# A change to a kernel

A Trainium2 kernel in raw Bass. Each change is traced through the code before it is run; then its result is given, and at the end why.

## The inputs

From the reference program:

~~~python
kernel_name = 'mk_seq_preln_d2_jaxref_r4_1a75cc'
~~~

The reference program's inputs, by name, type and shape:

~~~text
L0_attn_x: float32 [2, 1024, 1024]
L0_attn_wq: float32 [1024, 1024]
L0_attn_wk: float32 [1024, 256]
L0_attn_wv: float32 [1024, 256]
L0_attn_wo: float32 [1024, 1024]
L0_ffn_W_res: float32 [16, 1024]
L0_ffn_W_pre: float32 [4, 1024]
L0_ffn_W_post: float32 [4, 1024]
L0_ffn_H_res_base: float32 [4, 4]
L0_ffn_H_pre_base: float32 [4]
L0_ffn_H_post_base: float32 [4]
L0_ffn_gate: float32 [1]
L0_ffn_W_branch: float32 [256, 256]
L1_attn_Wq: float32 [1024, 1024]
L1_attn_Wk: float32 [1024, 256]
L1_attn_Wv: float32 [1024, 256]
L1_attn_Wo: float32 [1024, 1024]
L1_ffn_W_base: float32 [1024, 1024]
L1_ffn_b_base: float32 [1024]
L1_ffn_W_gate: float32 [8, 1024]
L1_ffn_W_thr: float32 [1024]
L1_ffn_b_thr: float32 [1]
L1_ffn_A_w: float32 [8, 16, 1024]
L1_ffn_B_w: float32 [8, 1024, 16]
~~~

## The kernel

This version passes the check below. Parts that the changes do not touch are left out, as marked.

~~~python
from contextlib import ExitStack, contextmanager
import numpy as np
import concourse.bass as bass
from concourse import mybir
F32 = mybir.dt.float32
F32R = mybir.dt.float32r
BF16 = mybir.dt.bfloat16
ALU = mybir.AluOpType
ACT = mybir.ActivationFunctionType
AX = mybir.AxisListType
P = 128
B, S, D = 2, 1024, 1024
T = B * S
NT = T // P
ST_ = S // P
KC = D // P
HD = 32
NG = 8
GH = 4
BANK = 512
# ... lines 21 to 36 left out
def score_uses():
    out = []
    for qt in range(ST_):
        for kc in range(qt // 4 + 1):
            n = min(BANK, (qt + 1) * P - kc * BANK)
            m = BANK // n if BANK % n == 0 else 1
            for h in range(0, GH, m):
# ... lines 44 to 46 left out
SECOND_HALF = [qt for qt, *_ in USES].index(ST_ // 2)
# ... lines 48 to 52 left out
def iteration(full_s=True, proj=True, ahead=False):
    steps = [[("ST", e + 1, 0), ("ST", e + 1, 1), ("PV", e, 0), ("PV", e, 1)] for e in range(NU)]
    steps[-1] = steps[-1][2:]
    after = {step: [] for unit in steps for step in unit}
# ... lines 57 to 81 left out
    if ahead:
        for i in range(ST_):
# ... lines 84 to 86 left out
            after[steps[i + 2][2]] += [("XC", i)] + [("XL", i + NX_AHEAD)] * (i + NX_AHEAD < ST_)
# ... lines 88 to 110 left out
                k += 1
            if n == S_STEPS:
                out.append(("MT", 0))
    assert k == len(USES)
    return out[PIECES:]
S_STEPS = 3 * PIECES - 5
VALUES = (3, 4)
LO_ORDER = (0, 1, 2, 5)
def bank_plan(order, spare=()):
    last, plan, n, held = {}, {}, 0, None
    for step in order:
        what = step[0]
        if what == "P" and step[-1] == 0:
            held = spare[len([k for k in plan if k[0] == "P"]) % len(spare)] if spare else \
                min((0, 1), key=lambda x: last.get(x, -1))
            plan[step[:-1]] = [None, held, last.get(held, -1)]
        if what == "P" and step[-1] == PIECES - 1:
            plan[step[:-1]][0] = n
            last[held], held = n, None
            n += 1
        if what in ("S", "MT", "VT"):
            bank = min((x for x in (0, 1) if x != held), key=lambda x: last.get(x, -1))
            plan[step] = [n, bank, last.get(bank, -1)]
            last[bank] = n
            n += 1
    return plan, n
def attention(nc, sem, layer, x_in, wqkv, cos_in, sin_in, swap, oT_d):
    kT_d = nc.dram_tensor(f"kT_{layer}", (2, B, NG * HD, S), F32, kind="Internal").ap()
    q_d = nc.dram_tensor(f"q_{layer}", (2, 2, P, S), F32, kind="Internal").ap()
    m_d = nc.dram_tensor(f"rowmax_{layer}", (2, GH * ST_, P), F32, kind="Internal").ap()
    scale = 1.0 / float(np.sqrt(np.float32(HD)))
    s = {n: sem(f"a{layer}_{n}") for n in (
        "const", "table", *(f"xf{i}" for i in range(NX_BUF)), *(f"xl{i}" for i in range(NX_AHEAD)), "stats", "pow", "z_ready", "zT_ready", "zT_hi", "zT_evac",
        "wl0", "wl1", "w_hi", "w_ready", "sh_ready", "sh_free", "roped", "q_hi", "q_lo", "v_ready",
        "k_out", "q_out", "qs00", "qs01", "qs10", "qs11", "ks0", "ks1", "mx_ready", "mT_ready", "m_out", "mr0", "mr1", "st_ready",
        "exp_done", "mask_done", "pv_done", "acc_copied", "norm_done", "vg_ready", "os0", "os1",
        "padded", "pool_turn", "dve_turn", "sp_turn", "pe_turn")}
    x_first, x_loaded = [s[f"xf{i}"] for i in range(NX_BUF)], [s[f"xl{i}"] for i in range(NX_AHEAD)]
    w_loaded = (s["wl0"], s["wl1"])
    max_row, o_stored = (s["mr0"], s["mr1"]), (s["os0"], s["os1"])
    stacked, k_stacked = [[s[f"qs{i}{c}"] for c in range(2)] for i in range(2)], (s["ks0"], s["ks1"])
    QS, KS = 3 * 16, 3 * 16
    ZT0, W0, SH0, R0, E0, PV0, AC0, N0, ST0, DMA0 = 4, 2, 1, 4, 2, 2, 2, 1, 2, 16
    pro, body, body6, body7 = prologue(), iteration(), iteration(proj=False), iteration(False, False)
    ahead7 = iteration(False, False, True)
    plan_pro, U_PRO = bank_plan(pro, spare=(2, 3, 4, 5))
    plan = {id(order): bank_plan(order)[0] for order in (body, body6, body7, ahead7)}
    U_IT, U_IT6 = bank_plan(body)[1], bank_plan(body6)[1]
    U_BATCH = U_PRO + 6 * U_IT + U_IT6 + 1
    RB = 20
    with ExitStack() as ctx:
        def sb(name, shape, dt=F32):
            return ctx.enter_context(nc.sbuf_tensor(f"a{layer}_{name}", shape, dt))
        ident = sb("ident", [P, P])
        edge = sb("edge", [P, BANK], BF16)
        ones = sb("ones", [P, HD])
        nhalf = sb("nhalf", [P, 1])
        cos = sb("cos", [P, S])
        sin = sb("sin", [P, S])
        xin = [sb(f"xin{i}", [P, D]) for i in range(2)]
        stat = [sb(f"stat{i}", [P, 2, 6]) for i in range(2)]
        mv = [sb(f"mv{i}", [P, 4]) for i in range(2)]
        xT = [sb(f"xT_{n}", [P, KC, S], F32R) for n in ("hi", "lo")]
        wraw = [sb(f"wraw{i}", [P, KC, P]) for i in range(2)]
        w = [[sb(f"w_{n}{i}", [P, KC, P], F32R) for n in ("hi", "lo")] for i in range(2)]
        rot = [sb(f"rot{i}", [P, BANK]) for i in range(2)]
        swp = [sb(f"swp{i}", [P, BANK]) for i in range(2)]
        stg = [sb(f"stg_{n}", [P, S], F32R) for n in ("hi", "lo")]
        qst = [sb(f"qst{i}", [P, GH, S], F32R) for i in range(2)]
        kst = [sb(f"kst{i}", [P, S], F32R) for i in range(2)]
        vT = sb("vT", [P, S])
        vall = sb("vall", [P, ST_, NG * HD])
        vg = [sb(f"vg{i}", [P, ST_, HD]) for i in range(2)]
        prob = [sb(f"prob{i}", [P, GH, BANK]) for i in range(2)]
        mx = sb("mx", [P, 2, GH * ST_])
        mT = sb("mT", [GH * ST_, P])
        pvs = sb("pvs", [P, BANK])
        dens = sb("dens", [P, BANK])
        oT = [sb(f"oT{i}", [P, BANK]) for i in range(2)]
        pst = ctx.enter_context(nc.psum_tensor(f"a{layer}_pst", [P, 2, 2, BANK], F32))
        psh = ctx.enter_context(nc.psum_tensor(f"a{layer}_psh", [P, 2, BANK], F32))
        ppv = ctx.enter_context(nc.psum_tensor(f"a{layer}_ppv", [P, BANK], F32))
        pden = ctx.enter_context(nc.psum_tensor(f"a{layer}_pden", [P, BANK], F32))
        xbuf = [x[:, :] for x in xin] + [p[:, 2 * i:2 * i + 2, :].rearrange("p h n -> p (h n)")
                                         for p in prob for i in range(2)]
        x_next = [x[:, :] for x in xin] + [vT[:, :], wraw[0][:, :, :].rearrange("p k n -> p (k n)")]
        mx_hq = [mx[:, i, :].rearrange("p (h q) -> p h q", q=ST_) for i in range(2)]
        block = ctx.enter_context(nc.Block())
        def bank(i):
            return psh[:, i, :] if i < 2 else pst[:, (i - 2) // 2, i % 2, :]
        def pst_banks(k, half):
            return pst[:, k % 2, half, :]
        def psh_banks(k, half):
            return psh[:, half, :]
        def batches(eng, batch):
            with eng.Fori(0, B - 1) as b:
                batch(b, False)
            batch(B - 1, True)
        def over_groups(b, eng, group, last):
            u0 = 1 + b * U_BATCH + U_PRO
            with eng.Fori(0, NG // 2 - 1) as j:
                for par in range(2):
                    group(body, b, j * 2 + par, j, par, u0 + (j * 2 + par) * U_IT)
            group(body6, b, NG - 2, NG // 2 - 1, 0, u0 + 6 * U_IT)
            group(body7 if last else ahead7, b, NG - 1, NG // 2 - 1, 1, u0 + 6 * U_IT + U_IT6)
        @block.sync
        def _(sp):
            def load_w(n, chunk, par):
                sp.wait_ge(s["w_ready"], n + 1)
                sp.dma_start(wraw[par][:, :, :], wqkv[chunk]).then_inc(w_loaded[par], 16)
            def store_k(b, p):
                sp.wait_ge(s["q_lo"], b * RB + 2 * p + 2)
                for part in range(2):
                    sp.dma_start(kT_d[part, ds(b, 1), p * P:(p + 1) * P, :].rearrange("o p n -> p (o n)"),
                                 stg[part][:, :].bitcast(F32)).then_inc(s["k_out"], 16)
            def stack_queries(u, par, c):
                cols = slice(c * BANK, (c + 1) * BANK)
                for part in range(2):
                    sp.dma_start(q_d[par, part, :, cols], stg[part][:, cols].bitcast(F32)).then_inc(s["q_out"], 16)
                sp.wait_ge(s["q_out"], (u + 1) * 32)
                for row, part in enumerate((0, 1, 0)):
                    sp.dma_start(qst[par][row * HD:(row + 1) * HD, :, cols].bitcast(F32),
                                 q_d[par, part, :, cols].rearrange("(h p) n -> p h n", p=HD))\
                        .then_inc(stacked[par][c], 16)
            def stack_keys(b, g, par):
                for row, part in enumerate((0, 0, 1)):
                    src = kT_d[part, ds(b, 1), ds(g * HD, HD), :].rearrange("o p n -> p (o n)")
                    sp.dma_start(kst[par][row * HD:(row + 1) * HD, :].bitcast(F32), src).then_inc(k_stacked[par], 16)
            def row_max(b, g, par):
                n = b * NG + g
                sp.wait_ge(s["mT_ready"], n + 1)
                sp.dma_start(m_d[par], mT[:, :]).then_inc(s["m_out"], 16)
                sp.wait_ge(s["m_out"], DMA0 + n * 16 + 16)
                sp.dma_start(qst[par][P - 1:P, :, :].rearrange("o h n -> o (h n)").bitcast(F32),
                             m_d[par].rearrange("a (o n) -> o (a n)", o=1)).then_inc(max_row[par], 16)
            def store_o(b, g, qc):
                sp.wait_ge(s["norm_done"], N0 + (b * NG + g) * 2 + qc + 1)
                sp.dma_start(oT_d[ds(g, 1), :, ds(b * ST_ + qc * 4, 4), :].rearrange("o p t n -> p (o t) n"),
                             oT[qc][:, :].rearrange("p (t n) -> p t n", n=P)).then_inc(o_stored[qc], 16)
            def group(order, b, g, gh, par, u):
                n = b * NG + g
                for what, k, *_ in order:
                    if what == "WL":
                        load_w(b * N_WCHUNK + g + 8, g + 8, par)
                    if what == "RS" and k == 0:
                        sp.wait_ge(s["st_ready"], ST0 + (n * NU + CHUNK_END[0]) * 2 + 2)
                        sp.wait_ge(s["q_lo"], b * RB + 4 + (g + 2) * 2 + 1)
                        stack_queries(b * 2 * NG + (g + 2) * 2, par, 0)
                    if what == "RK":
                        sp.wait_ge(s["st_ready"], ST0 + n * 2 * NU + 2 * NU)
                        sp.sem_inc(s["sp_turn"], 1)
                        stack_keys(b, g + 2, par)
                    if what == "RS" and k == 1:
                        sp.wait_ge(s["q_lo"], b * RB + 4 + (g + 1) * 2 + 2)
                        stack_queries(b * 2 * NG + (g + 1) * 2 + 1, 1 - par, 1)
                    if what == "MT":
# ... lines 267 to 269 left out
                    if what == "XL":
                        if k == 0:
                            sp.wait_ge(s["w_ready"], W0 + (b + 1) * N_WCHUNK + 1)
                            sp.sem_inc(s["sp_turn"], 1)
                        if k >= NX_AHEAD:
                            sp.wait_ge(s["zT_ready"], ZT0 + ((b + 1) * ST_ + k - NX_AHEAD) * 2 + 2)
                            sp.sem_inc(s["sp_turn"], 1)
                        sp.dma_start(x_next[k % NX_AHEAD], x_in[ds((b + 1) * S + k * P, P), :])\
                            .then_inc(x_loaded[k % NX_AHEAD], 16)
            for credited in (s["m_out"], *o_stored):
                sp.sem_inc(credited, DMA0)
            for k in range(ST_):
# ... lines 282 to 289 left out
            def batch(b, last):
                sp.wait_ge(s["zT_ready"], ZT0 + (b + 1) * 2 * ST_)
                sp.sem_inc(s["sp_turn"], 1)
                for p in range(2, 8):
# ... lines 294 to 296 left out
                    if p in (4, 7):
                        g = p // 7
                        sp.wait_ge(s["k_out"], b * 64 + 64)
                        sp.sem_inc(s["sp_turn"], 1)
                        sp.wait_ge(s["st_ready"], ST0 + b * NG * 2 * NU)
                        sp.sem_inc(s["sp_turn"], 1)
                        if g == 1:
                            row_max(b, 0, 0)
                        stack_keys(b, g, g)
                        for c in range(2 - g):
                            sp.wait_ge(s["q_lo"], b * RB + 4 + 2 * g + c + 1)
                            stack_queries(b * 2 * NG + g * 2 + c, g, c)
                over_groups(b, sp, group, last)
            batches(sp, batch)
            for qc in range(NQC):
                sp.wait_ge(o_stored[qc], DMA0 + 16 * B * NG)
            for par in range(2):
                sp.wait_ge(w_loaded[par], 16 * (B * N_WCHUNK // 2 + 1))
        @block.gpsimd
        def _(pool):
            def reciprocal_deviation(tile, k):
                pool.wait_ge(s["stats"], tile + 1)
                pool.tensor_tensor(mv[k % 2][:, 3:4], mv[k % 2][:, 2:3], nhalf[:, :], ALU.pow).then_inc(s["pow"], 1)
            def w_lo(n, par):
                pool.wait_ge(s["w_hi"], n + 1)
                pool.sem_inc(s["pool_turn"], 1)
                pool.tensor_tensor(w[par][1][:, :, :], wraw[par][:, :, :], w[par][0][:, :, :].bitcast(F32),
                                   ALU.subtract).then_inc(s["w_ready"], 1)
            def turn_over(u, c):
                pool.wait_ge(s["sh_free"], SH0 + u + 1)
                pool.sem_inc(s["pool_turn"], 1)
                pool.tensor_tensor(swp[c][:, :], swp[c][:, :], sin[:, c * BANK:(c + 1) * BANK], ALU.mult)
                pool.drain()
                pool.tensor_tensor(rot[c][:, :], rot[c][:, :], swp[c][:, :], ALU.add).then_inc(s["roped"], 1)
            def part_lo(r, c):
                cols = slice(c * BANK, (c + 1) * BANK)
                pool.wait_ge(s["q_hi"], r + 1)
                pool.sem_inc(s["pool_turn"], 1)
                pool.tensor_tensor(stg[1][:, cols], rot[c][:, :], stg[0][:, cols].bitcast(F32), ALU.subtract)\
                    .then_inc(s["q_lo"], 1)
            def copy_v(b, g, par):
                pool.sem_inc(s["pool_turn"], 1)
                pool.tensor_copy(vg[par][:, :, :], vall[:, :, ds(g * HD, HD)]).then_inc(s["vg_ready"], 1)
            def group(order, b, g, gh, par, u):
                n = b * NG + g
                for step in order:
                    what, e, *half = step
                    if what == "P" and step[-1] == PIECES - 1:
                        i, _, _ = plan[id(order)][step[:-1]]
                        turn_over(u + i, 0 if e == "next" else e)
                    if what == "LO":
                        part_lo(b * RB + 4 + (g + 2 - e) * 2 + e, e)
                    if what == "WS":
                        w_lo(b * N_WCHUNK + g + 7, 1 - par)
                    if what == "ST" and half == [1] and e in DIAGONAL:
                        off = unit_offset(e)
                        pool.wait_ge(s["exp_done"], E0 + (n * NU + e) * 2 + 2)
                        pool.sem_inc(s["pool_turn"], 1)
                        blk = prob[e % 2][:, :, off:off + P]
                        pool.affine_select(out=blk, in_=blk, compare_op=ALU.is_ge, fill=0.0, base=0,
                                           pattern=[[0, GH], [1, P]], channel_multiplier=-1)\
                            .then_inc(s["mask_done"], 1)
                    if what == "XS":
                        reciprocal_deviation((b + 1) * ST_ + e, e)
                if order is body:
                    pool.wait_ge(s["pv_done"], PV0 + n * NU + NU)
                    copy_v(b, g + 2, par)
            pool.memset(ident[:, :], 0.0)
            pool.memset(edge[:, :], 0.0)
            pool.memset(ones[:, :], 1.0)
            pool.memset(nhalf[:, :], -0.5)
            pool.drain()
            pool.affine_select(out=ident[:, :], in_=ident[:, :], compare_op=ALU.not_equal, fill=1.0, base=0,
                               pattern=[[-1, P]], channel_multiplier=1)
            pool.affine_select(out=edge[:, BANK - P:], in_=edge[:, BANK - P:], compare_op=ALU.is_ge, fill=MASKED,
                               base=0, pattern=[[-1, P]], channel_multiplier=1)
            pool.drain().then_inc(s["const"], 1)
            pool.drain().then_inc(s["w_ready"], W0)
            pool.drain().then_inc(s["roped"], R0)
            for k in range(ST_):
                reciprocal_deviation(k, k)
                if k == 5:
                    w_lo(0, 0)
            pool.drain()
            for i in range(2):
                pool.memset(kst[i][96:P, :].bitcast(F32), -1.0)
                pool.drain()
                pool.memset(kst[i][96:P - 1, :].bitcast(F32), 0.0)
                pool.drain()
                pool.memset(qst[i][96:P - 1, :, :].bitcast(F32), 0.0)
                pool.drain()
            pool.drain().then_inc(s["padded"], 1)
            pool.wait_ge(s["table"], 32)
            turn_over(0, 0)
            def batch(b, last):
                w_lo(b * N_WCHUNK + 1, 1)
                for step in pro:
                    what, p, *piece = step
                    if what == "P" and piece[1] == PIECES - 1:
                        c = piece[0]
                        i, _, _ = plan_pro[step[:-1]]
                        u = 1 + b * U_BATCH + i
                        if c == 0:
                            w_lo(b * N_WCHUNK + p + 1, (p + 1) % 2)
                        if p in VALUES:
                            pool.wait_ge(s["sh_free"], SH0 + u + 1)
                            pool.sem_inc(s["pool_turn"], 1)
                            pool.drain().then_inc(s["roped"], 1)
                        else:
                            turn_over(u, c)
                        if c == 1 and p not in VALUES:
                            for h in range(2 if p < 5 else 1):
                                part_lo(b * RB + 2 * LO_ORDER.index(p) + h, h)
                    if what == "VT" and p == VALUES[1] and piece == [1]:
                        pool.wait_ge(s["v_ready"], b * 4 + 4)
                        copy_v(b, 0, 0)
                        copy_v(b, 1, 1)
                over_groups(b, pool, group, last)
            batches(pool, batch)
        @block.scalar
        def _(act):
            def w_hi(n, half_n, par):
                act.wait_ge(w_loaded[par], half_n * 16 + 16)
                act.wait_ge(s["roped"], 2 * n + 2)
                act.activation(w[par][0][:, :, :], wraw[par][:, :, :], ACT.Copy).then_inc(s["w_hi"], 1)
            def xT_hi(tile, k, banks):
                for half in range(2):
                    act.wait_ge(s["zT_ready"], ZT0 + tile * 2 + half + 1)
                    act.activation(xT[0][:, 4 * half:4 * half + 4, k * P:(k + 1) * P],
                                   banks(k, half).rearrange("p (k n) -> p k n", n=P), ACT.Copy).then_inc(s["zT_hi"], 1)
            def part_hi(n, c):
                act.wait_ge(s["roped"], R0 + 2 * n + c + 1)
                act.activation(stg[0][:, c * BANK:(c + 1) * BANK], rot[c][:, :], ACT.Copy).then_inc(s["q_hi"], 1)
            def group(order, b, g, gh, par, u):
                n = b * NG + g
                for what, k, *part in order:
                    if what == "ST":
                        off = unit_offset(k)
                        half = part[0]
                        if half == 0:
                            act.wait_ge(s["pv_done"], n * NU + k + 1)
                        act.wait_ge(s["st_ready"], ST0 + (n * NU + k) * 2 + half + 1)
                        act.activation(prob[k % 2][:, 2 * half:2 * half + 2, off:], pst[:, half, :, off:],
                                       ACT.Exp, scale=scale).then_inc(s["exp_done"], 1)
                    if what == "PV" and part == [1] and k in CHUNK_END:
                        q = n * 2 + CHUNK_END.index(k)
                        act.wait_ge(s["pv_done"], PV0 + n * NU + k + 1)
                        act.wait_ge(s["norm_done"], q + 1)
                        act.copy(pvs[:, :], ppv[:, :]).then_inc(s["acc_copied"], 1)
                        act.copy(dens[:, :], pden[:, :]).then_inc(s["acc_copied"], 1)
                    if what == "WS":
                        w_hi(b * N_WCHUNK + g + 7, b * 6 + gh + 3 + par, 1 - par)
                    if what == "XC":
                        xT_hi((b + 1) * ST_ + k, k, psh_banks)
                    if what == "HI" and k == 0:
                        act.wait_ge(stacked[1 - par][0], (b * 4 + gh + par + 1) * QS)
                        part_hi(b * N_WCHUNK + g + 6, 0)
                    if what == "HI" and k == 1:
                        act.wait_ge(stacked[par][1], (b * 4 + gh + 1) * QS)
                        part_hi(b * N_WCHUNK + g + 5, 1)
            act.drain().then_inc(s["exp_done"], E0)
            act.drain().then_inc(s["acc_copied"], AC0)
            for k in range(ST_):
                xT_hi(k, k, pst_banks)
                if k == 1:
                    w_hi(0, 0, 0)
            def batch(b, last):
                for p in range(6):
                    w_hi(b * N_WCHUNK + p + 1, b * 6 + (p + 1) // 2, (p + 1) % 2)
                    if p == 1:
                        act.wait_ge(s["k_out"], b * 64 + 32)
                    if p == 2:
# ... lines 469 to 472 left out
                        for c in range(2 if p < 5 else 1):
                            part_hi(b * N_WCHUNK + p, c)
                over_groups(b, act, group, last)
            batches(act, batch)
        @block.vector
        def _(dve):
            def statistics(buf, k):
                for i in range(2):
                    dve.bn_stats(stat[k % 2][:, i, :], buf[:, i * BANK:(i + 1) * BANK])
                dve.drain()
                dve.bn_aggr(mv[k % 2][:, 0:2], stat[k % 2][:, :, :])
                dve.drain()
                dve.tensor_scalar(mv[k % 2][:, 2:3], mv[k % 2][:, 1:2], LN_EPS, None, ALU.add)\
                    .then_inc(s["stats"], 1)
            def normalise(tile, buf, k):
                dve.wait_ge(s["pow"], tile + 1)
                dve.tensor_scalar(buf, buf, mv[k % 2][:, 0:1], mv[k % 2][:, 3:4], ALU.subtract, ALU.mult)\
                    .then_inc(s["z_ready"], 1)
            def xT_lo(tile, k, banks):
                for half in range(2):
                    dve.wait_ge(s["zT_hi"], tile * 2 + half + 1)
                    at = (slice(None), slice(4 * half, 4 * half + 4), slice(k * P, (k + 1) * P))
                    dve.tensor_tensor(xT[1][at], banks(k, half).rearrange("p (k n) -> p k n", n=P),
                                      xT[0][at].bitcast(F32), ALU.subtract).then_inc(s["zT_evac"], 1)
            def rotate(u, at, c, free, before):
                dve.wait_ge(free, before)
                dve.sem_inc(s["dve_turn"], 1)
                dve.drain()
                dve.wait_ge(s["sh_ready"], u + 1)
                dve.tensor_tensor(rot[c][:, :], bank(at), cos[:, c * BANK:(c + 1) * BANK], ALU.mult)
                dve.stream_shuffle(swp[c][:, :], bank(at), swap).then_inc(s["sh_free"], 1)
            def maximum(u, at, k):
                qt, kc, n, heads, last = USES[k]
                m = len(heads)
                dve.wait_ge(s["sh_ready"], u + 1)
                if last:
                    dve.sem_inc(s["dve_turn"], 1)
                    for i, h in enumerate(heads):
                        scores = psh[:, at, i * n:(i + 1) * n]
                        part = dve.tensor_tensor_reduce(scores, scores, edge[:, BANK - n:], 1.0, 2 * MASKED,
                                                        ALU.add, ALU.max, mx_hq[kc][:, h, qt:qt + 1])
                else:
                    part = dve.tensor_reduce(mx_hq[kc][:, heads[0]:heads[0] + m, qt],
                                             psh[:, at, 0:m * n].rearrange("p (m n) -> p m n", n=n), AX.X, ALU.max)
                part.then_inc(s["sh_free"], 1)
            def max_rows(u, at):
                dve.tensor_tensor(mx_hq[0][:, :, 4:], mx_hq[0][:, :, 4:], mx_hq[1][:, :, 4:], ALU.max)\
                    .then_inc(s["mx_ready"], 1)
                dve.wait_ge(s["sh_ready"], u + 1)
                dve.tensor_copy(mT[:, :], psh[0:GH * ST_, at, 0:P]).then_inc(s["sh_free"], 1)
                dve.drain().then_inc(s["mT_ready"], 1)
            def group(order, b, g, gh, par, u):
                n = b * NG + g
                for step in order:
                    what, k = step[:2]
                    if what == "P" and step[-1] == PIECES - 1:
                        i, at, _ = plan[id(order)][step[:-1]]
                        c = 0 if k == "next" else k
                        rotate(u + i, at, c, s["q_lo"], (b + 1) * RB if k == "next" else b * RB + 4 + (g + 1) * 2 + c + 1)
                    if what == "S":
                        i, at, _ = plan[id(order)][step]
                        maximum(u + i, at, k)
                    if what == "MT":
                        i, at, _ = plan[id(order)][step]
                        dve.drain()
                        dve.wait_ge(s["m_out"], DMA0 + (n + 1) * 16)
                        max_rows(u + i, at)
                    if what == "XS":
                        i = k % NX_AHEAD
                        dve.wait_ge(x_loaded[i], (b * (ST_ // NX_AHEAD) + k // NX_AHEAD) * 16 + 16)
                        statistics(x_next[i], k)
                    if what == "XN":
                        normalise((b + 1) * ST_ + k, x_next[k % NX_AHEAD], k)
                    if what == "XC":
                        xT_lo((b + 1) * ST_ + k, k, psh_banks)
                    if what == "NORM":
                        q = n * 2 + k
                        dve.drain()
                        dve.wait_ge(s["acc_copied"], AC0 + 2 * q + 2)
                        dve.reciprocal(dens[:, :], dens[:, :])
                        dve.drain()
                        dve.wait_ge(o_stored[k], DMA0 + n * 16)
                        dve.tensor_tensor(oT[k][:, :], pvs[:, :], dens[:, :], ALU.mult).then_inc(s["norm_done"], 1)
            dve.drain().then_inc(s["zT_evac"], ZT0)
            dve.drain().then_inc(s["sh_free"], SH0)
            dve.drain().then_inc(s["norm_done"], N0)
            for k in range(ST_ + 2):
                if k < ST_:
                    dve.wait_ge(x_first[k % NX_BUF], k // NX_BUF * 16 + 16)
                    statistics(xbuf[k % NX_BUF], k)
                if 1 <= k <= ST_:
                    normalise(k - 1, xbuf[(k - 1) % NX_BUF], k - 1)
                if k >= 2:
                    xT_lo(k - 2, k - 2, pst_banks)
            dve.wait_ge(s["table"], 32)
            dve.wait_ge(s["sh_ready"], 1)
            dve.tensor_tensor(rot[0][:, :], bank(0), cos[:, 0:BANK], ALU.mult)
            dve.stream_shuffle(swp[0][:, :], bank(0), swap).then_inc(s["sh_free"], 1)
            def batch(b, last):
                for step in pro:
                    what, p = step[:2]
                    if what == "P":
                        c, piece = step[2:]
                        if piece < PIECES - 1:
                            continue
                        i, at, _ = plan_pro[step[:-1]]
                        u = 1 + b * U_BATCH + i
                        if p in VALUES:
                            dve.wait_ge(s["sh_ready"], u + 1)
                            dve.tensor_copy(vT[:, c * BANK:(c + 1) * BANK], bank(at)).then_inc(s["sh_free"], 1)
                        else:
                            free = (s["q_lo"], b * RB + 2 * LO_ORDER.index(p) - 2 + c + 1) if p else                                 (s["pv_done"], PV0 + b * NG * NU)
                            rotate(u, at, c, *free)
                    if what == "VT":
                        i, at, _ = plan_pro[step]
                        c = step[2]
                        dve.wait_ge(s["sh_ready"], 1 + b * U_BATCH + i + 1)
                        dve.tensor_copy(vall[:, 4 * c:4 * c + 4, (p - VALUES[0]) * P:(p - VALUES[0] + 1) * P],
                                        bank(at).rearrange("p (k n) -> p k n", n=P)).then_inc(s["sh_free"], 1)
                        dve.drain().then_inc(s["v_ready"], 1)
                    if what == "S":
                        i, at, _ = plan_pro[step]
                        maximum(1 + b * U_BATCH + i, at, p)
                    if what == "MT":
                        i, at, _ = plan_pro[step]
                        dve.drain()
                        dve.wait_ge(s["m_out"], DMA0 + b * NG * 16)
                        max_rows(1 + b * U_BATCH + i, at)
                over_groups(b, dve, group, last)
            batches(dve, batch)
        @block.tensor
        def _(pe):
            def project(n, u, where, par, c, piece):
                _, at, prev = where
                if piece == 0:
                    pe.wait_ge(s["w_ready"], W0 + n + 1)
                    pe.wait_ge(s["sh_free"], SH0 + u + prev + 1)
                passes = [(k, a, x) for k in range(KC) for a, x in ((0, 0), (0, 1), (1, 0))]
                step = len(passes) // PIECES
                for i in range(piece * step, (piece + 1) * step):
                    k, a, x = passes[i]
                    mm = pe.matmul(bank(at), w[par][a][:, k, :], xT[x][:, k, c * BANK:(c + 1) * BANK],
                                   start=(i == 0), stop=(i == len(passes) - 1))
                if piece == PIECES - 1:
                    mm.then_inc(s["sh_ready"], 1)
            def x_transposes(tile, k, buf, banks, n_banks):
                pe.wait_ge(s["z_ready"], tile + 1)
                for half in range(2):
                    pe.wait_ge(s["zT_evac"], ZT0 + tile * 2 + half + 1 - n_banks)
                    for i in range(4):
                        tr = pe.transpose(banks(k, half)[:, i * P:(i + 1) * P],
                                          buf[:, (4 * half + i) * P:(4 * half + i + 1) * P], ident[:, :])
                    tr.then_inc(s["zT_ready"], 1)
            def row_scores(u, where, par, k):
                _, at, prev = where
                qt, kc, n, heads, _ = USES[k]
                pe.wait_ge(s["sh_free"], SH0 + u + prev + 1)
                for i, h in enumerate(heads):
                    mm = pe.matmul(psh[:, at, i * n:(i + 1) * n], qst[par][0:P - 1, h, qt * P:(qt + 1) * P],
                                   kst[par][0:P - 1, kc * BANK:kc * BANK + n], start=True, stop=True,
                                   skip_group_check=True)
                mm.then_inc(s["sh_ready"], 1)
            def transpose_max(n, u, where):
# ... lines 636 to 638 left out
                pe.transpose(psh[0:GH * ST_, at, 0:P], mx[:, 0, :], ident[:, :]).then_inc(s["sh_ready"], 1)
            def group(order, b, g, gh, par, u):
                n = b * NG + g
                for step in order:
                    what, k = step[:2]
                    if what == "XT":
                        if k == 0:
                            pe.wait_ge(s["sh_free"], SH0 + u)
                            pe.sem_inc(s["pe_turn"], 1)
                        x_transposes((b + 1) * ST_ + k, k, x_next[k % NX_AHEAD], psh_banks, 2)
                    if what == "P" and k == "next":
                        if step[-1] == 0:
                            pe.wait_ge(s["zT_evac"], ZT0 + (b + 2) * 2 * ST_)
                            pe.sem_inc(s["pe_turn"], 1)
# ... lines 653 to 663 left out
                    if what == "ST":
# ... lines 665 to 670 left out
                        for hh in range(2):
                            mm = pe.matmul(pst[:, half, hh, off:], kst[par][:, ki * P:(ki + 1) * P],
                                           qst[par][:, 2 * half + hh, qc * BANK + off:(qc + 1) * BANK],
                                           start=True, stop=True)
                        mm.then_inc(s["st_ready"], 1)
                    if what == "PV":
# ... lines 677 to 689 left out
                        for h in range(GH):
                            mm = pe.matmul(acc[h * HD:(h + 1) * HD, off:], lhs, prob[k % 2][:, h, off:],
# ... lines 692 to 695 left out
            pe.sem_inc(s["zT_ready"], ZT0)
            pe.sem_inc(s["pv_done"], PV0)
            pe.sem_inc(s["st_ready"], ST0)
            for k in range(ST_):
                x_transposes(k, k, xbuf[k % NX_BUF], pst_banks, 4)
                if k >= ST_ // 2:
                    if k == ST_ // 2:
                        pe.wait_ge(s["zT_evac"], ZT0 + ST_)
                    for i in range(2 * PIECES // ST_):
                        project(0, 0, (0, 0, -1), 0, 0, (k - ST_ // 2) * 2 * PIECES // ST_ + i)
            def batch(b, last):
                pe.wait_ge(s["exp_done"], E0 + b * NG * NU * 2)
                pe.sem_inc(s["pe_turn"], 1)
                pe.wait_ge(s["zT_evac"], ZT0 + (b + 1) * 2 * ST_)
                pe.sem_inc(s["pe_turn"], 1)
                for step in pro:
# ... lines 712 to 725 left out
                    if what == "S":
                        if p == 0:
                            pe.wait_ge(s["padded"], 1)
                            pe.sem_inc(s["pe_turn"], 1)
# ... lines 730 to 736 left out
                pe.sem_inc(s["pe_turn"], 1)
                over_groups(b, pe, group, last)
            batches(pe, batch)
def output_projection(nc, sem, layer, oT_d, wo, x_in, x_out):
    s = {n: sem(f"o{layer}_{n}") for n in (
        *(f"wl{k}" for k in range(KC)), "w_hi", "w_lo", "ol0", "ol1", "o_hi", "o_lo", "x0", "x1", "mm", "sum", "st0", "st1")}
    w_loaded, o_loaded, x_loaded, stored = ([s[f"wl{k}"] for k in range(KC)], (s["ol0"], s["ol1"]), (s["x0"], s["x1"]),
                                            (s["st0"], s["st1"]))
    M0, L0, S0, DMA0 = 8, 2, 4, 16
    TURNS = NT // 4
    with ExitStack() as ctx:
        def sb(name, shape, dt=F32):
            return ctx.enter_context(nc.sbuf_tensor(f"o{layer}_{name}", shape, dt))
# ... lines 750 to 757 left out
        def _(sp):
# ... lines 759 to 764 left out
            for i in range(2):
                sp.sem_inc(stored[i], DMA0)
# ... lines 767 to 771 left out
            def turn(j, more):
                for q in range(4):
                    sp.wait_ge(stored[q % 2], DMA0 + (j * 2 + q // 2) * 16)
# ... lines 775 to 785 left out
            for i in range(2):
                sp.wait_ge(stored[i], DMA0 + 16 * NT // 2)
# ... lines 788 to 803 left out
        def _(dve):
# ... lines 805 to 810 left out
            for k in range(KC):
                dve.wait_ge(s["w_hi"], k + 1)
                dve.tensor_tensor(w[1][:, k, :], wraw[k][:, :], w[0][:, k, :].bitcast(F32), ALU.subtract)\
                    .then_inc(s["w_lo"], 1)
# ... lines 815 to 832 left out
        def _(pe):
            pe.sem_inc(s["mm"], M0)
            def turn(j, first=False):
                for q in range(4):
# ... lines 837 to 844 left out
                    for products in groups:
                        pe.wait_ge(s["sum"], (j * 4 + q) * 2 + products[-1][1] + 1)
                        for i, (k, half, a, x) in enumerate(products):
                            if len(groups) == 1 and i % 6 == 0:
                                pe.wait_ge(s["w_lo"], k + 1)
# ... lines 850 to 863 left out
def mixing_layer(nc, sem, oT_d, wo, x_in, w24, base24, gate, w_branch, x_out):
    s = {n: sem(f"h_{n}") for n in (
        "const", "small", *(f"wl{k}" for k in range(KC)), "w_hi", "w_lo", "ol0", "ol1", "o_hi", "o_lo", "x0", "x1", "mm", "sum",
# ... lines 867 to 869 left out
    M0, L0, S0, ZR0, ZT0, LG0, RD0, MX0, DMA0 = 4, 2, 2, 4, 2, 2, 2, 2, 16
    PR0, PT0, YR0, Y0, MI0 = 1, 1, 1, 1, 2
    HALF = NS // 2
    with ExitStack() as ctx:
        def sb(name, shape, dt=F32):
            return ctx.enter_context(nc.sbuf_tensor(f"h_{name}", shape, dt))
# ... lines 876 to 885 left out
        nhalf = sb("nhalf", [P, NT])
# ... lines 887 to 907 left out
        py = ctx.enter_context(nc.psum_tensor("h_py", [P, BANK], F32))
# ... lines 909 to 911 left out
        def spread(v, n=NS):
            return v.unsqueeze(3).broadcast_to([P, NT, v.shape[2], n])
# ... lines 914 to 924 left out
        def _(sp):
# ... lines 926 to 931 left out
            def load_x(t, j, par):
                sp.wait_ge(x_loaded[par], DMA0 + j * 16)
                sp.dma_start(tile(x, t), x_in[ds(t * P, P), :]).then_inc(x_loaded[par], 16)
            for i in range(2):
                sp.sem_inc(x_loaded[i], DMA0)
# ... lines 937 to 946 left out
            sp.wait_ge(s["w_lo"], KC)
# ... lines 948 to 956 left out
        def _(pool):
            pool.memset(ident[:, :], 0.0)
            pool.memset(nhalf[:, :], -0.5)
# ... lines 960 to 962 left out
            with pool.Fori(0, NT // 2) as j:
                for par in range(2):
                    pool.wait_ge(s["stats"], j * 2 + par + 1)
                    pool.tensor_tensor(mvt[par][:, 3:4], mvt[par][:, 2:3], nhalf[:, 0:1], ALU.pow)\
                        .then_inc(s["rstd"], 1)
            pool.wait_ge(s["rms_in"], 1)
            pool.tensor_tensor(rms[:, :], rms_e[:, :], nhalf[:, :], ALU.pow).then_inc(s["rms"], 1)
# ... lines 970 to 1042 left out
        def _(dve):
# ... lines 1044 to 1050 left out
            for k in range(KC):
                dve.wait_ge(s["w_hi"], k + 1)
                dve.tensor_tensor(w[:, 1, k, :], wraw[k], w[:, 0, k, :].bitcast(F32), ALU.subtract)\
                    .then_inc(s["w_lo"], 1)
                if k == 0:
                    o_lo(0, 0)
            def turn(t, j, par, first, last):
                if not last:
                    o_lo(t + 1, 1 - par)
                dve.wait_ge(x_loaded[par], DMA0 + j * 16 + 16)
# ... lines 1061 to 1090 left out
            dve.tensor_tensor(lg[:, :, :], lg[:, :, :], rms[:, :].unsqueeze(2).broadcast_to([P, NT, NL]), ALU.mult)
            dve.drain()
            dve.tensor_tensor(lg[:, :, :], lg[:, :, :], base[:, :].unsqueeze(1).broadcast_to([P, NT, NL]), ALU.add)
# ... lines 1094 to 1111 left out
            dve.reciprocal(g[:, 2:3], g[:, 2:3])
# ... lines 1113 to 1123 left out
            dve.reciprocal(sums[:, :, :], sums[:, :, :])
# ... lines 1125 to 1127 left out
            def normalise(axis):
# ... lines 1129 to 1131 left out
                dve.reciprocal(r64[:, :, :], r64[:, :, :])
# ... lines 1133 to 1164 left out
        def _(pe):
# ... lines 1166 to 1190 left out
            pe.sem_inc(s["mm"], M0)
            pe.sem_inc(s["zT_ready"], ZR0)
            pe.sem_inc(s["logit"], LG0)
            pe.sem_inc(s["pre_ready"], PR0)
            pe.sem_inc(s["y_ready"], YR0)
            pe.sem_inc(s["mix"], MI0)
            pe.wait_ge(s["o_lo"], L0 + 1)
            for k in range(KC):
                pe.wait_ge(s["w_lo"], k + 1)
# ... lines 1200 to 1252 left out
def expert_ffn(nc, sem, x_in, w_base, w_small, w_b, bias, b_thr, x_out):
    s = {n: sem(f"e_{n}") for n in (
        "const", "small", *(f"w{i}" for i in range(N_RAW)), "w_hi", "w_lo", "x0", "x1", "x2", "x3", "stats", "pow", "z", "zT_ready",
# ... lines 1256 to 1259 left out
    ZT0, HL0, DN0, ZR0, DMA0 = 2, 2, 4, 4, 16
    TURNS = NT // 4
    with ExitStack() as ctx:
        def sb(name, shape, dt=F32):
            return ctx.enter_context(nc.sbuf_tensor(f"e_{name}", shape, dt))
        ident = sb("ident", [P, P])
        nhalf = sb("nhalf", [P, 1])
# ... lines 1267 to 1298 left out
        def _(sp):
            def load_x(t, q, j):
                sp.wait_ge(stored[q], DMA0 + j * 16)
# ... lines 1302 to 1305 left out
            for q in range(4):
                sp.sem_inc(stored[q], DMA0)
# ... lines 1308 to 1322 left out
            for q in range(4):
                sp.wait_ge(stored[q], DMA0 + 16 * TURNS)
        @block.gpsimd
        def _(pool):
            pool.memset(ident[:, :], 0.0)
            pool.memset(nhalf[:, :], -0.5)
# ... lines 1329 to 1332 left out
            def rstd(t, par):
                pool.wait_ge(s["stats"], t + 1)
                pool.tensor_tensor(mv[par][:, 3:4], mv[par][:, 2:3], nhalf[:, :], ALU.pow).then_inc(s["pow"], 1)
# ... lines 1336 to 1373 left out
        def _(dve):
# ... lines 1375 to 1385 left out
            def normalise(t, par, q):
                dve.wait_ge(s["pow"], t + 1)
# ... lines 1388 to 1396 left out
            def experts(t, par):
# ... lines 1398 to 1407 left out
                dve.reciprocal(sc[:, 2:4], sc[:, 0:2])
# ... lines 1409 to 1421 left out
                dve.reciprocal(sc[:, 6:7], sc[:, 4:5])
# ... lines 1423 to 1425 left out
                dve.tensor_tensor(hw[:, :].rearrange("p (e r) -> p e r", r=NR),
                                  pex[:, par, 0:ER].rearrange("p (e r) -> p e r", r=NR),
                                  ge[:, 0:NE].unsqueeze(2).broadcast_to([P, NE, NR]), ALU.mult).then_inc(s["hw"], 1)
# ... lines 1429 to 1444 left out
            for i, (_, n, dst) in enumerate(W):
                dve.wait_ge(s["w_hi"], i + 1)
                dve.tensor_tensor(dst[1], wraw[i][:, :].rearrange("p (k n) -> p k n", k=n), dst[0].bitcast(F32),
                                  ALU.subtract).then_inc(s["w_lo"], 1)
# ... lines 1449 to 1464 left out
        def _(pe):
# ... lines 1466 to 1474 left out
            def products(t, par, last=False, first=False):
                pe.wait_ge(s["zT_lo"], ZT0 + 2 * t + 2)
                pe.wait_ge(s["hw_lo"], t + 1)
                if first:
                    pe.wait_ge(s["w_lo"], 2)
# ... lines 1480 to 1488 left out
                for half in range(2):
                    pe.wait_ge(s["done"], 2 * t + half + 1)
                    n = 0
                    for k in range(KC):
                        if first and half == 0:
                            pe.wait_ge(s["w_lo"], 2 + k + 1)
# ... lines 1495 to 1501 left out
                if first:
                    pe.wait_ge(s["w_lo"], N_RAW)
# ... lines 1504 to 1510 left out
            pe.sem_inc(s["zT_ready"], ZR0)
# ... lines 1512 to 1528 left out
def build(nc, x, wqkv, rope, wo, ffn0, ffn1, out):
# ... lines 1530 to 1533 left out
    swaps = [[i ^ 1 for i in range(HD)], [(i + HD // 2) % HD for i in range(HD)]]
# ... lines 1535 to 1544 left out
def rope_tables(pair_of, sign_of):
    freq = (1.0 / np.float32(THETA) ** (np.arange(0, HD, 2, dtype=np.float32) / np.float32(HD))).astype(np.float32)
    ang = np.outer(freq[pair_of], np.arange(S, dtype=np.float32)).astype(np.float32)
    cos, sin = np.cos(ang).astype(np.float32), (np.sin(ang) * sign_of[:, None]).astype(np.float32)
    return np.tile(cos, (GH, 1)), np.tile(sin, (GH, 1))
# ... lines 1550 to 1552 left out
def laid_out(a):
    i = np.arange(HD)
    rope = [rope_tables(i // 2, np.where(i % 2 == 0, -1, 1).astype(np.float32)),
            rope_tables(i % (HD // 2), np.where(i < HD // 2, -1, 1).astype(np.float32))]
# ... lines 1557 to 1560 left out
    out = {
# ... lines 1562 to 1567 left out
        "base24": np.broadcast_to(base24, (P, NL)),
        "gate": np.broadcast_to(a["L0_ffn_gate"], (P, 1)),
# ... lines 1570 to 1573 left out
        "bias": np.broadcast_to(a["L1_ffn_b_base"], (P, D)),
        "b_thr": np.broadcast_to(a["L1_ffn_b_thr"], (P, 1)),
# ... lines 1576 to 1591 left out
~~~

## The check

Each version is built for the chip and then run in the instruction-level simulator with its race detector on. The run must end, and the outputs must be finite and agree with the reference within bounds. A version can fail by a data race, a semaphore race, a deadlock, NaN or inf, wrong values, a read of memory that it has not written, or a refusal by the build. The simulator fills memory that was never written with NaN and refuses most reads of bytes that still belong to an earlier tile.

## Change 1, to the kernel above

~~~diff
--- before.py
+++ after.py
@@ -388,6 +388,9 @@
             pool.drain().then_inc(s["padded"], 1)
             pool.wait_ge(s["table"], 32)
             turn_over(0, 0)
+            pool.drain()
+            pool.tensor_tensor(rot[0][:, :], rot[0][:, :], nhalf[:, 0:1].broadcast_to([P, BANK]), ALU.pow)
+            pool.drain()
             def batch(b, last):
                 w_lo(b * N_WCHUNK + 1, 1)
                 for step in pro:
~~~

### Trace

1. The diff has one hunk, in the gpsimd block after the single start-up `turn_over(0, 0)`.
   - It adds a `pool.drain()`, a `tensor_tensor` that overwrites `rot[0]` ([128, 512] fp32, SBUF) with `rot[0] ** nhalf`, and a second `pool.drain()`.
   - The exponent is `nhalf[:, 0:1]` broadcast over BANK = 512 columns.
   - No semaphore is waited on or incremented. No PSUM bank, shape or allocation changes.

2. Is the added instruction legal? Output and both inputs are SBUF, so the Trainium skill's ban on GpSimd touching PSUM is not met. Shapes are [128, 512] on all three operands, all fp32. `ALU.pow` already stands in a gpsimd `tensor_tensor` in `reciprocal_deviation`. The broadcast steps 0 along the free dimension and keeps the partition in dim 0. This closes with no build refusal visible.

3. Who writes the inputs first? `pool.memset(nhalf[:, :], -0.5)` is followed by `pool.drain()` in the same stream. `rot[0]` is written by vector: `dve.tensor_tensor(rot[0][:, :], bank(0), cos[:, 0:BANK], ALU.mult)`. The next vector instruction, the shuffle, increments `sh_free` to SH0 + 1 = 2, which `turn_over(0, 0)` awaits. Then `pool.tensor_tensor(rot[0], rot[0], swp[0], ALU.add)` rewrites it, and the new drain separates that from the power. Each core also works on its own 16 partitions. No unwritten read arises.

4. Who reads `rot[0]`, and on what signal? `turn_over` ends with `.then_inc(s["roped"], 1)` attached to the add.
   - The counter starts with `pool.drain().then_inc(s["roped"], R0)`, R0 = 4, so the add brings it to 5.
   - `part_hi(n, c)` waits `act.wait_ge(s["roped"], R0 + 2 * n + c + 1)`. For n = 0, c = 0 that is 5.
   - It then reads the whole `rot[0]` into `stg[0][:, 0:512]`.

   The add alone therefore releases scalar, while the power comes after the add and announces nothing.

5. Could something else hold scalar back until the power is done? In batch 0, p = 0, scalar runs `w_hi(1, 0, 1)`, which needs `w_loaded[1]` at 16 and `roped` at 4. Neither comes from an instruction after the power: 4 is the start-up credit. `w_loaded[1]` comes from a sync load. Its issue condition is partly in left-out lines, but `load_w(n, ...)` waits on `w_ready` at n + 1, and `W0` = 2 plus `w_lo(0, 0)` gives at most 3 before the power. Some lines before `part_hi` in the scalar loop are left out, but the visible ones concern p == 1 and p == 2. The next `roped` increment, 6, is for c = 1. The first pool increment after the second drain is `w_lo(1, 1)`, on `w_ready`; it waits for `w_hi(1)`, not the reverse. No printed edge runs from the power to `part_hi(0, 0)`.

6. Does any edge run the other way, from scalar's read to the power? `part_lo` waits on `q_hi`, but it comes later in the pool stream. Before the power only `pool.drain()` stands, and it covers pool work alone. So the power's write and scalar's read of `rot[0]` are unordered both ways. The new drains separate pool from pool only. This suspicion stands: a data race on all 512 columns.

7. How close do they run? Pool reaches `turn_over` after memsets of `kst` and `qst`, so scalar may already be parked at `roped >= 5`. Both proceed from the same add's completion: scalar reads as pool drains and starts the power. The conflict occurs in batch 0's first unit.

8. What are the values? `rot[0]` holds rotated projections of layer-normalised data, of both signs. A negative base to −0.5 is NaN. If the write lands before scalar reads, or before `part_lo` reads `rot[0]` later, NaN reaches `stg[1]`, then the queries or keys. So even a quiet ordering spoils the result.

9. Other effects: vector's next write to `rot[0]` waits on `q_lo`, which `part_lo` raises on pool after the power, so that pair is ordered. Counts of `roped`, `sh_free` and `w_ready` are unchanged, so no deadlock or semaphore fault follows.

10. Two faults remain. The unordered pair on `rot[0]` holds on every schedule, because `roped` = 5 is signalled before the power. The NaN is also nearly certain, and could be reported first only if NaN is stopped at the power itself, before the pair is compared. The forecast is a data race between gpsimd's power and scalar's `part_hi(0, 0)`.

Verdict before the run: it fails with a data race (chance of passing: 2 in 100).

### Result

The version failed with a data race.

~~~text
RaceCondition: Single-core race (core 0)
WRITE(a0_rot0) without proper synchronization with prior op READ(a0_rot0) which is Activation instruction #19, but this WRITE is only synchronized with Activation instructions through #17.
Prior Instruction I-1584 : ACT Activation wait:S[a0_roped]>=5 out=[dt.float32r@a0_stg_hi_set:[[1024, 128], [1, 512]]] in=[dt.float32@a0_rot0_set:[[512, 128], [1, 512]], 0, 1, 0] func=ActivationFunctionType.Copy  update:S[a0_q_hi]++1
Current Instruction I-720 :  PL TensorTensor out=[dt.float32@a0_rot0_set:[[512, 128], [1, 512]]] in=[dt.float32@a0_rot0_set:[[512, 128], [1, 512]], dt.float32@a0_nhalf_set:[[1, 128], [0, 512]]] op=AluOpType.pow 
~~~

## Trying a fix

Step 6 found this. The message's WRITE is I-720, the power on `a0_rot0`; its prior READ is I-1584, `part_hi(0, 0)`, released by `a0_roped` >= 5. The power is synchronised with Activation only through #17, and that read is #19. The result needs a destination scalar never reads, and a positive base.

~~~diff
--- before.py
+++ after.py
@@ -390,5 +390,7 @@
             turn_over(0, 0)
             pool.drain()
-            pool.tensor_tensor(rot[0][:, :], rot[0][:, :], nhalf[:, 0:1].broadcast_to([P, BANK]), ALU.pow)
+            pool.tensor_tensor(swp[0][:, :], rot[0][:, :], rot[0][:, :], ALU.mult)
+            pool.drain()
+            pool.tensor_tensor(swp[0][:, :], swp[0][:, :], nhalf[:, 0:1].broadcast_to([P, BANK]), ALU.pow)
             pool.drain()
             def batch(b, last):
~~~

`rot[0]` is now only read, so scalar's read cannot conflict and the keys keep their values. `swp[0]` is free after the add and the drain; vector refills it only after `q_lo` reaches 1, raised by `part_lo` behind the power and its drain. Squaring removes negative bases, so the power is finite unless a product is zero. No counter or allocation changes. The remaining risks are an exact zero and an ordering in left-out lines, both small. Chance of passing: 92 in 100.

The patched version passed the check.

The run confirms that the patched version, not run on a chip, has no race and correct outputs. The patch cures the fault with no added cross-engine order, but gives up the in-place update: `swp[0]` gets 1/|`rot[0]`|, which nothing reads, instead of `rot[0]` to the -0.5. That vector refills `swp[0]` only after `q_lo` is 1 rests partly on the left-out start of `prologue()`. No other printed place needs the mend.

## Why change 1 failed

When the reader is on another engine, a buffer may not be rewritten after its ready increment unless waits, direct or through other engines, order the write after the read that the increment releases; the Trainium skill's architecture page says that engines synchronise only through semaphores. Before the change, Pool's add was its last write to `rot[0]` there, and vector's refill waits on `q_lo`, which follows `q_hi`. On a chip scalar might copy old, new or mixed data, and negative bases raised to -0.5 are not real numbers.

The trace in hindsight. The forecast was right, and steps 4 to 6 decided it. One detail of step 5 is false: the first Pool increment after the second drain is `pool.sem_inc(s["pool_turn"], 1)` inside `w_lo(1, 1)`, before the one on `w_ready`; no printed line waits on `pool_turn`, so the conclusion stands. Step 5 also rested partly on left-out scalar and sync lines; the message settles that none of them orders the pair. Step 8's NaN for negative bases was not reported, since the race stopped the run first. The patched version squares the base and leaves `rot[0]` alone, so its pass does not test that point.

To carry over. When a write to a buffer, in place or not, is added after the instruction that increments the buffer's ready semaphore, find the reader on another engine that this value releases and check whether waits, direct or through other engines, order the write after its read; drains on the writer's own engine do not order it.
